# A change to a kernel

A Trainium2 kernel in raw Bass. Each change is traced through the code before it is run; then its result is given, and at the end why.

## The inputs

The reference program's inputs, by name, type and shape:

~~~text
x: float32 [8, 1024, 128]
adj: float32 [8, 1024, 1024]
L0_gnn_W1: float32 [5, 128, 256]
L0_gnn_b1: float32 [5, 256]
L0_gnn_W2: float32 [5, 256, 128]
L0_gnn_b2: float32 [5, 128]
L0_gnn_fusion_w: float32 [5]
L1_gnn_epsilon: float32 []
L1_gnn_W1: float32 [128, 512]
L1_gnn_b1: float32 [512]
L1_gnn_rms_weight: float32 [512]
L1_gnn_W2: float32 [512, 128]
L1_gnn_b2: float32 [128]
L2_gnn_gamma: float32 [128]
L2_gnn_beta: float32 [128]
L2_gnn_W_self: float32 [128, 128]
L2_gnn_W_neigh: float32 [128, 128]
L3_gnn_W: float32 [128, 128]
L3_gnn_b: float32 [128]
~~~

## The kernel

This version passes the check below. Parts that the changes do not touch are left out, as marked.

~~~python
from contextlib import ExitStack
import numpy as np
import concourse.bass as bass
from concourse import mybir
B, N, D, HID = 8, 1024, 128, 512
P = 128
NB = N // P
HB = NB // 2
HALF = N // 2
KH = HID // P
G0, T0, S0 = 5, 2, 32
E0 = 256
N0 = 25
XS = 3
RS = 4
GROUPS = [list(range(25)), [0, 1, 2, 3, 4, 5, 6, 7, 8], [0, 9, 10, 11, 12, 13, 14], [6, 7, 8, 12, 13, 14],
          [3, 4, 5, 9, 10, 11]]
F32 = mybir.dt.float32
F32R = mybir.dt.float32r
ALU = mybir.AluOpType
ACT = mybir.ActivationFunctionType
AX = mybir.AxisListType
def cnt(graph, per_graph, c):
    return graph * per_graph + c
def need(eng, sem, value):
    if isinstance(value, int) and value <= 0:
        return
    eng.wait_ge(sem, value)
def build(nc, t_in, out):
    x_d, adjT_d = t_in["x"], t_in["adjT"]
    x0_d = nc.dram_tensor("x_layer0", (T0, P, D), F32).ap()
    with ExitStack() as ctx:
        def sb(name, shape, dt=F32, where=ctx):
            return where.enter_context(nc.sbuf_tensor(name, shape, dt))
        def sem(name):
            return ctx.enter_context(nc.semaphore(name))
        def bank(name):
            return ctx.enter_context(nc.psum_tensor(name, [P, HALF], F32))
        acc12 = [bank("acc12_0"), bank("acc12_1")]
        acc3 = [bank("acc3_0"), bank("acc3_1")]
        hid = [bank("hid_0"), bank("hid_1")]
        turn = bank("turn")
        mlp = bank("mlp")
        p1_bank = [turn, mlp]
        X = sb("X", [P, XS * N])
# ... lines 46 to 48 left out
        aggH, aggL = v2H, v2L = sb("v2H", [P, N], F32R), sb("v2L", [P, N], F32R)
# ... lines 50 to 72 left out
        stat6 = sb("stat6", [P, HB, 6])
        ln = ["ln1", "ln2a", "ln2b", "ln3"]
        def small(name, *shape):
            return {k: [sb(f"{name}_{k}_{g}", [P, *shape]) for g in range(2)] for k in ln}
# ... lines 77 to 84 left out
        rrms = sb("rrms", [P, 2])
        deg = sb("deg", [P, 16])
        dnz = sb("dnz", [P, 16])
        dz = sb("dz", [P, 16])
# ... lines 89 to 92 left out
        def sb0(name, shape, dt=F32):
            return sb(name, shape, dt, early)
# ... lines 95 to 144 left out
        sc_kept = sem("scales_kept")
        rs_mm, deg_steps, deg_pow = sem("rs_mm"), sem("deg_steps"), sem("deg_pow")
        ln_steps = {k: sem(k + "_steps") for k in ln}
        pow_done = {k: sem(k + "_pow") for k in ln}
        ln_rstd = {k: sem(k + "_rstd") for k in ln}
        relu_done = {k: sem(k + "_relu") for k in ("ln1", "ln2a")}
        h3_done = [sem("h3_done_0"), sem("h3_done_1")]
        vH = {k: sem(f"v{k}_hi") for k in (1, 2, 3)}
# ... lines 153 to 163 left out
        xnT_mm, xnT_copied, p1_mm, p1_copied, p2_mm = (sem(s) for s in ("xnT_mm", "xnT_copied", "p1_mm", "p1_copied", "p2_mm"))
        z_done, xz_done, sp_steps, x2_done = sem("z_done"), sem("x_relu_z"), sem("softplus_steps"), sem("x2_done")
        hT_mm, hT_copied, t3_mm, v3_steps = sem("hT_mm"), sem("hT_copied"), sem("t3_mm"), sem("v3_steps")
        oT_mm, o_scaled, x3_done = sem("oT_mm"), sem("o_scaled"), sem("x3_done")
        stored = [sem("stored_0"), sem("stored_1")]
        def xcols(graph, k0, k):
            return X[:, bass.ds((graph % XS) * N + k0 * D, k * D)]
        def tile_cols(graph, j, c0, c):
            return bass.ds(((graph + 1) % 2) * (NB * N) + j * N + c0, c)
        def blk(ap, k):
            return ap[:, k * D:(k + 1) * D]
        def by_block(ap):
            return ap.rearrange("p (k d) -> p k d", d=D)
        def over_blocks(ap, k=HB):
            return ap[:, :].unsqueeze(1).broadcast_to([P, k, D])
# ... lines 179 to 208 left out
            def load_x(c):
                sp.dma_start(by_block(xcols(c, 0, NB)),
                             x_d[bass.ds(c, 1)].rearrange("a (k p) d -> p (a k) d", p=P)).then_inc(xm_in, 16)
            def load_x0(c):
                sp.wait_ge(xm_in, cnt(c, 16, 16))
                sp.dma_start(xcols(c, 0, 1)[0:N0, :],
                             x0_d.rearrange("t (b n) d -> (t b) n d", n=S0)[bass.ds(c, 1), 0:N0, :]
                             .rearrange("a n d -> (a n) d")).then_inc(x0_in, 16)
            def load_tiles(c, j0, j1):
                for j in range(j0, j1):
                    if j >= RS:
                        sp.wait_ge(lo_ready, cnt(c, NB, (j - RS) // 2 * 2 + 2))
                    elif j == 0 and (not isinstance(c, int) or c):
                        sp.wait_ge(lo_ready, cnt(c - 1, NB, NB))
                        sp.wait_ge(summed, cnt(c - 1, 2 * (NB - 1), 2 * (NB - 1)))
                    sp.dma_start(raw[:, j % RS, :],
                                 adjT_d[bass.ds(c, 1), j * P:(j + 1) * P, :].rearrange("a p n -> p (a n)")
                                 ).then_inc(raw_in[j % RS], 16)
            def store(p):
                for g in range(2):
                    sp.wait_ge(x3_done, cnt(p, 2, g + 1))
                    sp.dma_start(out[bass.ds(p, 1), g * HALF:(g + 1) * HALF, :].rearrange("a (k p) d -> p (a k) d", p=P),
                                 by_block(xcols(p, g * HB, HB))).then_inc(stored[g], 16)
# ... lines 232 to 243 left out
        def _(pe):
            mm = nc.tensor.matmul
            def layer0():
# ... lines 247 to 251 left out
                for tt in range(T0):
                    pe.wait_ge(s0_dve, 8 + tt)
                    m = ma[:, tt, :, :].rearrange("p g n -> p (g n)")
                    mm(acc3[tt][:, :], h0[:, tt, :], m[:, 0:HALF], start=True, stop=True)
                    mm(hid[tt][:, 0:P], h0[:, tt, :], m[:, HALF:], start=True, stop=True).then_inc(s0_pe, 1)
                pe.wait_ge(l0_w, 16)
# ... lines 258 to 288 left out
            def a1_start(j):
                pe.wait_ge(lo_ready, j + 1)
                a_tile(0, acc12, 1, v1H, v1L, j, False)
            def split_mm(dst, sH, sL, mH, mL, start, stop):
                mm(dst, sH, mH, start=start, stop=False)
                mm(dst, sH, mL, start=False, stop=False)
                return mm(dst, sL, mH, start=False, stop=stop)
            def a_tile(graph, acc, which, H, L, j, last_stop):
                first = 1 if which == 1 and isinstance(graph, int) and graph == 0 else 0
                if j == HB or j == first:
                    pe.wait_ge(vH[which], cnt(graph, 2, j // HB + 1))
                    pe.wait_ge(vL[which], cnt(graph, 2, j // HB + 1))
                for g in range(2):
                    last = split_mm(acc[g][:, :], blk(H, j), blk(L, j), adjH[:, tile_cols(graph, j, g * HALF, HALF)],
                                    adjL[:, tile_cols(graph, j, g * HALF, HALF)], j == first, last_stop and j == NB - 1)
                    if last_stop and j == NB - 1 and which == 2:
                        last.then_inc(a2_mm, 1)
                return last
# ... lines 307 to 332 left out
            def phase_q(b, p):
                for s in range(NB + 3):
                    if b is not None and s < NB:
                        if s % HB == 0:
                            pe.wait_ge(agg_lo, cnt(b, 2, s // HB + 1))
                        if s >= 2:
                            pe.wait_ge(weighted, cnt(b, NB, s - 1))
                            pe.wait_ge(squared, cnt(b, NB, s - 1))
                        elif p is not None:
                            pe.wait_ge(z_done, cnt(p, 2, s + 1))
                        split_mm(hid[s % 2][:, :], blk(aggH, s), blk(aggL, s), w1H[:, :], w1L[:, :], True, False)
                        mm(hid[s % 2][:, :], onesR[:, :], b1R[:, :], start=False, stop=True).then_inc(w1_mm, 1)
                    if p is not None and s in (1, 4):
                        layer3_turn(b, p, s // 4)
                    if b is not None and s in (1, 2):
                        if s == 1:
                            pe.wait_ge(summed, cnt(b, 2 * (NB - 1), 2 * (NB - 1)))
                        for k in range((s - 1) * HB, s * HB):
                            last = mm(acc3[1][:, k:k + 1], blk(rowsum, k), ones[:, :], start=True, stop=True)
                        last.then_inc(rs_mm, 1)
                    if p is not None and s in (3, 5):
                        layer3_transform(b, p, s // 2 - 1)
                    if p is not None and b is not None and s >= NB:
                        a3_tiles(p, s - NB, s - NB + 1)
                    if b is not None and 2 <= s <= NB + 1:
                        k = s - 2
                        pe.wait_ge(silu_done, cnt(b, NB, k + 1))
                        if k >= 1:
                            pe.wait_ge(sT_copied, cnt(b, NB, k))
                        elif p is not None:
                            pe.wait_ge(p1_copied, cnt(p, 2, 1))
                        for h in range(KH):
                            last = nc.tensor.transpose(blk(turn, h), blk(u[k % 2], h), ident[:, :])
                        last.then_inc(turn_mm, 1)
                    if b is not None and s >= 3:
                        k = s - 3
                        pe.wait_ge(sT_copied, cnt(b, NB, k + 1))
                        if k >= 1:
                            pe.wait_ge(x1_done, cnt(b, NB, k))
                        elif p is not None:
                            pe.wait_ge(p1_copied, cnt(p, 2, 2))
                        for h in range(KH):
                            last = mm(mlp[:, 0:D], blk(sT, h), blk(w2, h), start=(h == 0), stop=(h == KH - 1))
                        last.then_inc(w2_mm, 1)
            def a3_tiles(p, j0, j1):
                for j in range(j0, j1):
                    if j == 0:
                        pe.wait_ge(v3_steps, cnt(p, 4, 4))
                    a_tile(p, acc3, 3, v3H, v3L, j, True).then_inc(a3_tile, 1)
            def a3_by_halves(p):
                for g in range(2):
                    for j in range(NB):
# ... lines 385 to 387 left out
                        cols = tile_cols(p, j, g * HALF, HALF)
                        last = split_mm(acc3[g][:, :], blk(v3H, j), blk(v3L, j), adjH[:, cols], adjL[:, cols],
                                        j == 0, j == NB - 1)
                        if g == 1 and j == 1:
# ... lines 392 to 394 left out
            def output_turn(p, g):
                pe.wait_ge(o_copied if g == 0 else o_copied2, cnt(p, 1, 1))
                for k in range(HB):
                    last = nc.tensor.transpose(blk(acc3[g], k), blk(colT, g * HB + k), ident[:, :])
                last.then_inc(oT_mm, 1)
            def layer3_turn(b, p, g):
                pe.wait_ge(h3_done[g], cnt(p, 1, 1))
                if g == 0:
                    if b is None:
                        pe.wait_ge(o_scaled, cnt(p - 1, 2, 2))
                else:
                    pe.wait_ge(hT_copied, cnt(p, 2, g))
                for k in range(HB):
                    last = nc.tensor.transpose(blk(acc3[0], k), blk(t[g], k), ident[:, :])
                last.then_inc(hT_mm, 1)
            def layer3_transform(b, p, g):
                pe.wait_ge(hT_copied, cnt(p, 2, g + 1))
                if g == 1:
                    pe.wait_ge(v3_steps, cnt(p, 4, 1))
                elif b is not None:
                    pe.wait_ge(deg_steps, cnt(b, 4, 1))
                else:
                    pe.wait_ge(p1_copied, cnt(p, 2, 2))
                for k in range(HB):
                    last = mm(blk(acc3[1] if b is not None else mlp, k), blk(fT, k), w3[:, :], start=True, stop=True)
                last.then_inc(t3_mm, 1)
            def xn_turn(b, g):
                pe.wait_ge(xn_steps, cnt(b, 4, 2 * g + 2))
                pe.wait_ge(weighted, cnt(b, NB, NB - 1 + g))
                pe.wait_ge(squared, cnt(b, NB, NB - 1 + g))
                for k in range(HB):
                    last = nc.tensor.transpose(blk(hid[g], k), blk(xn, k), ident[:, :])
                last.then_inc(xnT_mm, 1)
            def xn_self(b, g):
                pe.wait_ge(xnT_copied, cnt(b, 2, g + 1))
                if g == 0:
                    pe.wait_ge(sT_copied, cnt(b, NB, NB))
                else:
                    pe.wait_ge(x1_done, cnt(b, NB, NB))
                for k in range(HB):
                    last = mm(blk(p1_bank[g], k), blk(fT, k), wsum[:, :], start=True, stop=True)
                last.then_inc(p1_mm, 1)
# ... lines 437 to 467 left out
        def _(act):
# ... lines 469 to 475 left out
            def split_hi(c, j):
                act.wait_ge(raw_in[j % RS], cnt(c, 16 * (NB // RS), 16 * (j // RS + 1)))
                if j < NB - 2 and (not isinstance(c, int) or c >= 2):
                    act.wait_ge(a3_tile, cnt(c - 2, NB, j + 1))
                if j == 0 and (not isinstance(c, int) or c >= 1):
                    act.wait_ge(deg_steps, cnt(c - 1, 4, 3))
                a(adjH[:, tile_cols(c, j, 0, N)], raw[:, j % RS, :], ACT.Copy,
                  accum_out=deg[:, NB + j:NB + j + 1]).then_inc(hi_ready, 1)
            def layer0():
                split_hi(0, 0)
# ... lines 486 to 490 left out
                for tt in range(T0):
                    act.wait_ge(s0_pe, 2 + tt)
                    a(gt1[:, tt, 0:HALF], acc3[tt][:, :], ACT.Copy)
                    a(gt1[:, tt, HALF:], hid[tt][:, 0:P], ACT.Copy).then_inc(gt1_copied, 1)
                    split_hi(0, 2 + tt)
                for s in range(G0 + 2):
# ... lines 497 to 504 left out
                    if s >= 2:
                        r = s - 2
                        act.wait_ge(out_scaled, r + 1)
                        a(o0[:, 1, :], o0[:, 0, :], ACT.Relu, scale=cw[:, r:r + 1]).then_inc(out_weighted, 1)
                    if s < 2:
                        relu("ln1", 0, s)
                        v_hi(1, v1H, 0, s, relu_done["ln1"], s + 1)
                    if 2 <= s < 2 + NB - RS:
                        split_hi(0, RS + s - 2)
            def first_block():
                act.wait_ge(first_rstd, 1)
                a(blk(t1[0], 0), xcols(0, 0, 1), ACT.Relu, scale=rstd["ln1"][0][:, 0:1],
                  bias=shift["ln1"][0][:, 0:1]).then_inc(first_relu, 1)
                act.wait_ge(first_relu, 1)
                a(v1H[:, 0:D], blk(t1[0], 0), ACT.Copy).then_inc(first_hi, 1)
            def relu(kind, graph, g):
                act.wait_ge(ln_rstd[kind], cnt(graph, 2, g + 1))
                dst = t1[g] if kind == "ln1" else t[g]
                for k in range(HB):
                    last = a(blk(dst, k), xcols(graph, g * HB + k, 1), ACT.Relu, scale=rstd[kind][g][:, k:k + 1],
                             bias=shift[kind][g][:, k:k + 1])
                last.then_inc(relu_done[kind], 1)
            def v_hi(which, H, graph, g, ready, value):
                act.wait_ge(ready, value)
                a(H[:, g * HALF:(g + 1) * HALF], (t1 if which == 1 else t)[g][:, :], ACT.Copy).then_inc(vH[which], 1)
            def phase_p(b, p):
                if p is not None:
                    act.wait_ge(nb_copied2, cnt(p, 1, 1))
                    for g in range(2):
                        act.wait_ge(p1_mm, cnt(p, 2, g + 1))
                        a(z[g][:, :], p1_bank[g][:, :], ACT.Copy).then_inc(p1_copied, 1)
                    a(warm[:, :], ones[:, :], ACT.Exp)
                    if b is not None:
                        for j in range(NB - 2, NB):
                            split_hi(b, j)
                    for g in range(2):
                        act.wait_ge(z_done, cnt(p, 2, g + 1))
                        a(t[g][:, :], z[g][:, :], ACT.Abs).then_inc(sp_steps, 1)
                    for g in range(2):
                        act.wait_ge(sp_steps, cnt(p, 6, 1 + g))
                        a(t[g][:, :], t[g][:, :], ACT.Exp, scale=-1.0).then_inc(sp_steps, 1)
                    for g in range(2):
                        act.wait_ge(sp_steps, cnt(p, 6, 3 + g))
                        a(t[g][:, :], t[g][:, :], ACT.Ln, bias=1.0).then_inc(sp_steps, 1)
                if b is not None:
                    a(warm[:, :], ones[:, :], ACT.Silu)
                    agg_hi_part(b, 0)
                if p is not None:
                    act.wait_ge(ln_steps["ln3"], cnt(p, 6, 3))
                    for k in range(HB):
                        last = a(blk(t[0], k), xcols(p, k, 1), ACT.Relu, bias=negmean["ln3"][0][:, k:k + 1])
                    last.then_inc(h3_done[0], 1)
            def agg_hi_part(b, g):
                act.wait_ge(a1_mm, cnt(b, 2, g + 1))
                a(aggH[:, g * HALF:(g + 1) * HALF], acc12[g][:, :], ACT.Copy).then_inc(agg_hi, 1)
            def phase_q(b, p, c):
                for s in range(NB + 2):
                    if b is not None and s < NB:
                        act.wait_ge(w1_mm, cnt(b, NB, s + 1))
                        if s >= 2:
                            act.wait_ge(msq, cnt(b, NB, s - 1))
                        if not isinstance(b, int) or b or s:
                            act.wait_ge(squared, cnt(b, NB, s))
                        a(junk[:, :], hid[s % 2][:, :], ACT.Square, scale=HID ** -0.5,
                          accum_out=ss[:, s % 2:s % 2 + 1]).then_inc(squared, 1)
                        if s == 1:
                            agg_hi_part(b, 1)
                    if p is not None and s in (1, 4):
                        turn3_copy(p, s // 4)
                    if b is not None and 1 <= s <= NB:
                        k = s - 1
                        act.wait_ge(rms, cnt(b, NB, k + 1))
                        act.wait_ge(weighted, cnt(b, NB, k + 1))
                        a(u[k % 2][:, :], u[k % 2][:, :], ACT.Silu, scale=rrms[:, k % 2:k % 2 + 1]).then_inc(silu_done, 1)
                    if b is not None and 2 <= s <= NB + 1:
                        k = s - 2
                        act.wait_ge(turn_mm, cnt(b, NB, k + 1))
                        if k >= 1:
                            act.wait_ge(w2_mm, cnt(b, NB, k))
                        a(sT[:, :], turn[:, :], ACT.Copy).then_inc(sT_copied, 1)
                    if b is not None and s == NB:
                        relu("ln2a", b, 0)
            def turn3_copy(p, g):
                act.wait_ge(hT_mm, cnt(p, 2, g + 1))
                if g == 1:
                    act.wait_ge(t3_mm, cnt(p, 2, 1))
                else:
                    act.wait_ge(p1_mm, cnt(p, 2, 2))
                a(fT[:, :], acc3[0][:, :], ACT.Copy).then_inc(hT_copied, 1)
            def phase_r(b, p, c):
                if c is not None:
                    for j in range(3):
                        split_hi(c, j)
                if b is not None:
                    v_hi(2, v2H, b, 0, v2_scaled, cnt(b, 2, 1))
                    relu("ln2a", b, 1)
                if c is not None:
                    split_hi(c, 3)
                if p is not None:
                    act.wait_ge(a3_tile, cnt(p, NB, NB if b is not None else 1))
                    a(colT[:, 0:HALF], acc3[0][:, :], ACT.Copy).then_inc(o_copied, 1)
                if b is not None:
                    act.wait_ge(xnT_mm, cnt(b, 2, 1))
                    if p is not None:
                        act.wait_ge(t3_mm, cnt(p, 2, 2))
                    a(fT[:, :], hid[0][:, :], ACT.Copy).then_inc(xnT_copied, 1)
                if b is not None:
                    v_hi(2, v2H, b, 1, v2_scaled, cnt(b, 2, 2))
                if c is not None:
                    for j in range(4, NB - 2):
                        split_hi(c, j)
                    for g in range(2):
                        relu("ln1", c, g)
                    for g in range(2):
                        v_hi(1, v1H, c, g, relu_done["ln1"], cnt(c, 2, g + 1))
                if b is not None:
                    act.wait_ge(xnT_mm, cnt(b, 2, 2))
                    act.wait_ge(p1_mm, cnt(b, 2, 1))
                    a(fT[:, :], hid[1][:, :], ACT.Copy).then_inc(xnT_copied, 1)
                    act.wait_ge(a2_mm, cnt(b, 2, 1))
                    if p is not None:
                        act.wait_ge(oT_mm, cnt(p, 2, 2))
                    a(colT[:, 0:HALF], acc12[0][:, :], ACT.Copy).then_inc(nb_copied, 1)
            layer0()
            first_block()
            phase_p(0, None)
            phase_q(0, None, 1)
            phase_r(0, None, 1)
            with act.Fori(1, B - 1) as i:
                phase_p(i, i - 1)
                phase_q(i, i - 1, i + 1)
                phase_r(i, i - 1, i + 1)
            phase_p(B - 1, B - 2)
            phase_q(B - 1, B - 2, None)
            phase_r(B - 1, B - 2, None)
            phase_p(None, B - 1)
            phase_q(None, B - 1, None)
            phase_r(None, B - 1, None)
        @block.vector
        def _(dve):
            v = nc.vector
            def setup():
                v.memset(ones[:, :], 1.0)
                v.memset(rms_eps[:, :], 1e-6)
                v.memset(power[:, :], -0.5).then_inc(const_ready, 1)
            def layer0():
                dve.wait_ge(l0_in, 16 * 3)
                i2 = ident[:, :].unsqueeze(1).broadcast_to([P, T0, P])
                v.tensor_tensor(adj0, adj0, i2, ALU.add).then_inc(s0_dve, 1)
                for tt in range(T0):
                    last = v.bn_stats(st0[:, tt, :], xr[:, tt, :])
                last.then_inc(s0_dve, 1)
                v.tensor_reduce(fmx[:, 0:1], fus[:, :], AX.X, ALU.max).then_inc(s0_dve, 1)
                dve.wait_ge(s0_dve, 3)
                for tt in range(T0):
                    v.bn_aggr(mv0[:, tt, :], st0[:, tt, :])
                v.tensor_scalar(fmx[:, 1:2], fmx[:, 0:1], -1.0, None, ALU.mult).then_inc(s0_dve, 1)
                dve.wait_ge(s0_dve, 4)
                v.tensor_scalar(ve0[:, :], mv0[:, :, 1], 1e-5, None, ALU.add).then_inc(s0_dve, 1)
                dve.wait_ge(s0_pe, 1)
                v.tensor_tensor(dg0[:, 0, :].rearrange("p (t g) -> p t g", g=G0),
                                acc12[0][:, 0:T0 * G0].rearrange("p (t g) -> p t g", g=G0),
                                member.unsqueeze(1).broadcast_to([P, T0, G0]), ALU.mult).then_inc(s0_own, 1)
                dve.wait_ge(s0_own, 1)
                v.tensor_scalar(dg0[:, 1, :], dg0[:, 0, :], 0.0, None, ALU.not_equal)
                v.tensor_scalar(dg0[:, 2, :], dg0[:, 0, :], 0.0, None, ALU.is_equal).then_inc(s0_own, 1)
                dve.wait_ge(s0_own, 2)
                v.tensor_tensor(dg0[:, 2, :], dg0[:, 2, :], dg0[:, 0, :], ALU.add).then_inc(s0_dve, 1)
                dve.wait_ge(s0_pool, 1)
                for tt in range(T0):
                    last = v.tensor_scalar(h0[:, tt, :], xr[:, tt, :], mv0[:, tt, 0:1], rs0[:, tt:tt + 1],
                                           ALU.subtract, ALU.mult)
                last.then_inc(s0_dve, 1)
                dve.wait_ge(s0_pool, 2)
                v.tensor_tensor(di0[:, :], dg0[:, 3, :], dg0[:, 1, :], ALU.mult).then_inc(s0_own, 1)
                dve.wait_ge(s0_own, 3)
                for tt in range(T0):
                    v.tensor_tensor(ma[:, tt, :, :], adj0[:, tt, :].unsqueeze(1).broadcast_to([P, G0, P]),
                                    di0[:, tt * G0:(tt + 1) * G0].unsqueeze(2).broadcast_to([P, G0, P]), ALU.mult
                                    ).then_inc(s0_dve, 1)
                dve.wait_ge(s0_act, 1)
                v.reciprocal(fsum[:, 1:2], fsum[:, 0:1]).then_inc(s0_own, 1)
                dve.wait_ge(s0_own, 4)
                v.scalar_tensor_tensor(cw[:, :], fex[:, :], fsum[:, 1:2], member, ALU.mult, ALU.mult
                                       ).then_inc(s0_dve, 1)
                dve.wait_ge(xm_in, 16)
                for g in range(2):
                    stats("ln1", 0, g, xsrc(0, g))
                split_lo(0, 0)
                dve.wait_ge(l0_b, 16)
                for s in range(G0 + 2):
                    if s < G0:
                        dve.wait_ge(c1_mm, s + 1)
                        need(dve, g2_mm, s - 1)
                        for tt in range(T0):
                            q = tt * G0 + s
                            cols = slice(tt * E0, (tt + 1) * E0)
                            last = v.scalar_tensor_tensor(h10[:, s % 2, cols], hid[s % 2][:, cols], di0[:, q:q + 1],
                                                          b10[:, s * E0:(s + 1) * E0], ALU.mult, ALU.add)
                        last.then_inc(c1_scaled, 1)
                    if s >= 2:
                        r = s - 2
                        dve.wait_ge(out_mm, r + 1)
                        need(dve, out_weighted, r)
                        for tt in range(T0):
                            q = tt * G0 + r
                            last = v.scalar_tensor_tensor(o0[:, 0, tt * D:(tt + 1) * D], blk(mlp, tt), di0[:, q:q + 1],
                                                          b20[:, r * D:(r + 1) * D], ALU.mult, ALU.add)
                        last.then_inc(out_scaled, 1)
                    if s < RS - 1:
                        split_lo(0, s + 1)
                    if s in (3, 4):
                        v_lo(1, v1H, v1L, 0, s - 3)
                    if s >= 5:
                        weights(s - 3)
                    if s >= 2:
                        dve.wait_ge(out_weighted, r + 1)
                        v.tensor_tensor(in0[:, 0:T0 * D], in0[:, 0:T0 * D], o0[:, 1, :], ALU.add).then_inc(x0_added, 1)
                        if 3 <= s < G0 + 1:
                            split_lo(0, RS + s - 3)
                        dve.wait_ge(x0_added, r + 1)
            def first_block():
                v.tensor_copy(xcols(0, 0, 1)[0:N0, :], xr[0:N0, 0, :]).then_inc(x0_in, 16)
                dve.wait_ge(x0_in, 16)
                v.bn_stats(stat6[:, 0, :], xcols(0, 0, 1)).then_inc(first_steps, 1)
                dve.wait_ge(first_steps, 1)
                v.bn_aggr(mv["ln1"][0][:, 0, :], stat6[:, 0, :]).then_inc(first_steps, 1)
                dve.wait_ge(first_steps, 2)
                v.tensor_scalar(negmean["ln1"][0][:, 0:1], mv["ln1"][0][:, 0, 0:1], -1.0, None, ALU.mult)
                v.tensor_scalar(veps["ln1"][0][:, 0:1], mv["ln1"][0][:, 0, 1:2], 1e-5, None, ALU.add
                                ).then_inc(first_steps, 1)
                split_lo(0, NB - 1)
                weights(4)
                weights(5)
                dve.wait_ge(first_hi, 1)
                v.tensor_tensor(v1L[:, 0:D], blk(t1[0], 0), v1H[:, 0:D].bitcast(F32), ALU.subtract).then_inc(first_lo, 1)
            def weights(step):
                if step == 2:
                    dve.wait_ge(w_in, 16 * 5)
                    v.tensor_tensor(wsum[:, :], wself[:, :], wneigh, ALU.add)
                    v.tensor_copy(w1H[:, :], w1[:, :])
                    v.tensor_scalar(epsI[:, :], ident[:, :], eps[:, 0:1], None, ALU.mult)
                    v.tensor_copy(b1hi[:, :], b1r2[:, :])
                    v.tensor_copy(onesR[:, :], ones[0:2, :].broadcast_to([2, P])).then_inc(const_ready, 1)
                    return
                dve.wait_ge(const_ready, step - 1)
                if step == 3:
                    v.tensor_copy(epsH[:, :], epsI[:, :])
                    v.tensor_tensor(w1L[:, :], w1[:, :], w1H[:, :].bitcast(F32), ALU.subtract).then_inc(const_ready, 1)
                elif step == 4:
                    v.tensor_tensor(b1lo[:, :], b1r2[:, :], b1hi[:, :].bitcast(F32), ALU.subtract)
                    v.tensor_tensor(epsL[:, :], epsI[:, :], epsH[:, :].bitcast(F32), ALU.subtract).then_inc(const_ready, 1)
                elif step == 5:
                    v.tensor_scalar(b1lo[:, :], b1lo[:, :], ident[0:2, 1:2], None, ALU.mult).then_inc(const_ready, 1)
                elif step == 6:
                    v.scalar_tensor_tensor(b1R[:, :], b1hi[:, :].bitcast(F32), ident[0:2, 0:1], b1lo[:, :],
                                           ALU.mult, ALU.add).then_inc(const_ready, 1)
            def split_lo(c, j):
                dve.wait_ge(hi_ready, cnt(c, NB, j + 1))
                if j < RS and j % 2:
                    dve.wait_ge(summed, cnt(c, 2 * (NB - 1), 2 * j))
                cols = tile_cols(c, j, 0, N)
                v.tensor_tensor(adjL[:, cols], raw[:, j % RS, :], adjH[:, cols].bitcast(F32), ALU.subtract
                                ).then_inc(lo_ready, 1)
            def stats(kind, graph, g, source):
                steps = ln_steps[kind]
                v.tensor_copy(tick[:, 0:1], power[:, 0:1])
                for k in range(HB):
                    last = v.bn_stats(stat6[:, k, :], source(k))
                last.then_inc(steps, 1)
                dve.wait_ge(steps, cnt(graph, 6, 3 * g + 1))
                v.tensor_copy(tick[:, 1:2], power[:, 0:1])
                for k in range(HB):
                    last = v.bn_aggr(mv[kind][g][:, k, :], stat6[:, k, :])
                last.then_inc(steps, 1)
                dve.wait_ge(steps, cnt(graph, 6, 3 * g + 2))
                v.tensor_scalar(negmean[kind][g][:, :], mv[kind][g][:, :, 0], -1.0, None, ALU.mult)
                v.tensor_scalar(veps[kind][g][:, :], mv[kind][g][:, :, 1], 1e-5, None, ALU.add).then_inc(steps, 1)
            def v_lo(which, H, L, graph, g):
                dve.wait_ge(vH[which], cnt(graph, 2, g + 1))
                cols = slice(g * HALF, (g + 1) * HALF)
                v.tensor_tensor(L[:, cols], (t1 if which == 1 else t)[g][:, :], H[:, cols].bitcast(F32), ALU.subtract).then_inc(vL[which], 1)
            def xsrc(graph, g):
                return lambda k: xcols(graph, g * HB + k, 1)
            def tsrc(g):
                return lambda k: blk(t[g], k)
            def degrees(b):
                dve.wait_ge(rs_mm, cnt(b, 2, 2))
                v.tensor_copy(deg[:, 0:NB], acc3[1][:, 0:NB]).then_inc(deg_steps, 1)
                dve.wait_ge(deg_steps, cnt(b, 4, 1))
                dve.wait_ge(hi_ready, cnt(b, NB, NB))
                v.tensor_scalar(dz[:, :], deg[:, :], 0.0, None, ALU.is_equal)
                v.tensor_scalar(dnz[:, 0:NB], deg[:, 0:NB], 0.0, None, ALU.not_equal)
                v.tensor_scalar(dnz[:, NB:], deg[:, NB:], 0.0, -1.0, ALU.not_equal, ALU.mult).then_inc(deg_steps, 1)
                dve.wait_ge(deg_steps, cnt(b, 4, 2))
                v.tensor_tensor(dsafe[:, :], deg[:, :], dz[:, :], ALU.add).then_inc(deg_steps, 1)
            def agg_lo_part(b, g):
                dve.wait_ge(agg_hi, cnt(b, 2, g + 1))
                cols = slice(g * HALF, (g + 1) * HALF)
                v.tensor_tensor(aggL[:, cols], acc12[g][:, :], aggH[:, cols].bitcast(F32), ALU.subtract).then_inc(agg_lo, 1)
            def degrees_end(b):
                dve.wait_ge(deg_pow, cnt(b, 1, 1))
                v.tensor_tensor(sc_b[:, :], dpow[:, :], dnz[:, :], ALU.mult).then_inc(deg_steps, 1)
            def phase_p(b, p, c):
                if p is not None:
                    v.tensor_copy(sc_p[:, :], sc_b[:, :]).then_inc(sc_kept, 1)
                    dve.wait_ge(sc_kept, cnt(p, 1, 1))
                    for g in range(2):
                        dve.wait_ge(p1_copied, cnt(p, 2, g + 1))
                        dve.wait_ge(p2_mm, cnt(p, 2, g + 1))
                        for k in range(HB):
                            n = g * HB + k
                            last = v.scalar_tensor_tensor(blk(z[g], k), blk(hid[g], k), sc_p[:, NB + n:NB + n + 1],
                                                          blk(z[g], k), ALU.mult, ALU.add)
                        last.then_inc(z_done, 1)
                        dve.wait_ge(z_done, cnt(p, 2, g + 1))
                        v.scalar_tensor_tensor(xcols(p, g * HB, HB), z[g][:, :], 0.0, xcols(p, g * HB, HB),
                                               ALU.max, ALU.add).then_inc(xz_done, 1)
                    if b is not None:
                        for j in range(NB - 2, NB):
                            split_lo(b, j)
                if c is not None:
                    for g in range(2):
                        stats_1(c, g)
                if p is not None:
                    for g in range(2):
                        if b is not None and g == 1:
                            agg_lo_part(b, 0)
                        dve.wait_ge(sp_steps, cnt(p, 6, 5 + g))
                        v.tensor_tensor(xcols(p, g * HB, HB), xcols(p, g * HB, HB), t[g][:, :], ALU.add
                                        ).then_inc(x2_done, 1)
                        dve.wait_ge(x2_done, cnt(p, 2, g + 1))
                        stats("ln3", p, g, xsrc(p, g))
                elif b is not None:
                    agg_lo_part(b, 0)
            def phase_q(b, p, c):
                for s in range(NB + 3):
                    if b is not None and s < NB:
                        dve.wait_ge(w1_mm, cnt(b, NB, s + 1))
                        if s >= 2:
                            dve.wait_ge(turn_mm, cnt(b, NB, s - 1))
                        dve.wait_ge(squared, cnt(b, NB, s + 1))
                        v.tensor_tensor(u[s % 2][:, :], hid[s % 2][:, :], wrms[:, :], ALU.mult).then_inc(weighted, 1)
                        if s == 1:
                            agg_lo_part(b, 1)
                    if b is not None and s == 2:
                        degrees(b)
                    if b is not None and s >= 3:
                        k = s - 3
                        dve.wait_ge(w2_mm, cnt(b, NB, k + 1))
                        if k == 0:
                            dve.wait_ge(xb2, cnt(b, 1, 1))
                        v.tensor_tensor(xcols(b, k, 1), xcols(b, k, 1), mlp[:, 0:D], ALU.add).then_inc(x1_done, 1)
                    if p is not None and s == 2:
                        for k in range(HB):
                            last = v.tensor_scalar(blk(t[1], k), xcols(p, HB + k, 1), mv["ln3"][1][:, k, 0:1], 0.0,
                                                   ALU.subtract, ALU.max)
                        last.then_inc(h3_done[1], 1)
                    if p is not None and s in (3, 5):
                        g = s // 2 - 1
                        dve.wait_ge(pow_done["ln3"], cnt(p, 2, g + 1))
                        dve.wait_ge(t3_mm, cnt(p, 2, g + 1))
                        for k in range(HB):
                            bank3 = acc3[1] if b is not None else mlp
                            last = v.scalar_tensor_tensor(blk(t[g], k), blk(bank3, k), rstd["ln3"][g][:, k:k + 1],
                                                          b3bc, ALU.mult, ALU.add)
                        last.then_inc(v3_steps, 1)
                        dve.wait_ge(v3_steps, cnt(p, 4, 2 * g + 1))
                        for k in range(HB):
                            n = g * HB + k
                            last = v.tensor_scalar(blk(t[g], k), blk(t[g], k), sc_p[:, n:n + 1], None, ALU.mult)
                        last.then_inc(v3_steps, 1)
                    if p is not None and s in (4, 6):
                        g = s // 2 - 2
                        dve.wait_ge(v3_steps, cnt(p, 4, 2 * g + 2))
                        v.tensor_copy(v3H[:, g * HALF:(g + 1) * HALF], t[g][:, :]).then_inc(vH[3], 1)
                        v_lo(3, v3H, v3L, p, s // 2 - 2)
                    if b is not None and s == HB + 3:
                        dve.wait_ge(x1_done, cnt(b, NB, HB))
                        stats("ln2a", b, 0, xsrc(b, 0))
                    if b is not None and s == NB + 1:
                        xn_norm(b, 0)
            def xn_norm(b, g):
                dve.wait_ge(relu_done["ln2a"], cnt(b, 2, g + 1))
                stats("ln2b", b, g, tsrc(g))
                for k in range(HB):
                    last = v.scalar_tensor_tensor(blk(t[g], k), blk(t[g], k), mv["ln2b"][g][:, k, 0:1], gam[:, :],
                                                  ALU.subtract, ALU.mult)
                last.then_inc(xn_steps, 1)
            def xn_end(b, g):
                dve.wait_ge(pow_done["ln2b"], cnt(b, 2, g + 1))
                dve.wait_ge(xn_steps, cnt(b, 4, 2 * g + 1))
                if g == 1:
                    dve.wait_ge(xnT_mm, cnt(b, 2, 1))
                    dve.wait_ge(v2_scaled, cnt(b, 2, 1))
                for k in range(HB):
                    last = v.scalar_tensor_tensor(blk(xn, k), blk(t[g], k), rstd["ln2b"][g][:, k:k + 1], bet[:, :],
                                                  ALU.mult, ALU.add)
                last.then_inc(xn_steps, 1)
            def xn_scale(b, g):
                dve.wait_ge(xn_steps, cnt(b, 4, 2 * g + 2))
                for k in range(HB):
                    n = g * HB + k
                    last = v.tensor_scalar(blk(t[g], k), blk(xn, k), sc_b[:, n:n + 1], None, ALU.mult)
                last.then_inc(v2_scaled, 1)
            def output(b, p, g):
                dve.wait_ge(oT_mm, cnt(p, 2, g + 1))
                if b is not None:
                    dve.wait_ge(turn_mm, cnt(b, NB, NB))
                s_in = sc_p[:, g * HB:(g + 1) * HB].unsqueeze(2).broadcast_to([P, HB, D])
                v.scalar_tensor_tensor(by_block(z[g][:, :]), by_block(acc3[g][:, :]), 0.0, s_in,
                                       ALU.max, ALU.mult).then_inc(o_scaled, 1)
                dve.wait_ge(o_scaled, cnt(p, 2, g + 1))
                v.tensor_tensor(xcols(p, g * HB, HB), xcols(p, g * HB, HB), z[g][:, :], ALU.add
                                ).then_inc(x3_done, 1)
            def phase_r(b, p, c):
                if b is not None:
                    degrees_end(b)
                    xn_end(b, 0)
                    xn_scale(b, 0)
                    dve.wait_ge(x1_done, cnt(b, NB, NB))
                    stats("ln2a", b, 1, xsrc(b, 1))
                if b is not None:
                    v_lo(2, v2H, v2L, b, 0)
                if c is not None:
                    split_lo(c, 0)
                    split_lo(c, 1)
                if b is not None:
                    xn_norm(b, 1)
                if b is None:
                    output(b, p, 0)
                if p is not None:
                    dve.wait_ge(a3_tile, cnt(p, NB, NB if b is not None else 2))
                    v.tensor_copy(colT[:, HALF:], acc3[1][:, :]).then_inc(o_copied2, 1)
                if b is not None:
                    xn_end(b, 1)
                    xn_scale(b, 1)
                if c is not None:
                    split_lo(c, 2)
                if b is not None:
                    v_lo(2, v2H, v2L, b, 1)
                if c is not None:
                    split_lo(c, 3)
                if p is not None and b is not None:
                    output(b, p, 0)
                if c is not None:
                    split_lo(c, 4)
                if p is not None:
                    output(b, p, 1)
                if c is not None:
                    split_lo(c, 5)
                    v_lo(1, v1H, v1L, c, 0)
                if b is not None:
                    dve.wait_ge(a2_mm, cnt(b, 2, 2))
                    if p is not None:
                        dve.wait_ge(oT_mm, cnt(p, 2, 2))
                    v.tensor_copy(colT[:, HALF:], acc12[1][:, :]).then_inc(nb_copied2, 1)
                if c is not None:
                    v_lo(1, v1H, v1L, c, 1)
            def stats_1(c, g):
                if g == 0:
                    dve.wait_ge(x0_in, cnt(c, 16, 16))
                stats("ln1", c, g, xsrc(c, g))
            setup()
            layer0()
            first_block()
            weights(6)
            phase_p(0, None, 1)
            phase_q(0, None, 1)
            phase_r(0, None, 1)
            with dve.Fori(1, B - 1) as i:
                phase_p(i, i - 1, i + 1)
                phase_q(i, i - 1, i + 1)
                phase_r(i, i - 1, i + 1)
            phase_p(B - 1, B - 2, None)
            phase_q(B - 1, B - 2, None)
            phase_r(B - 1, B - 2, None)
            phase_p(None, B - 1, None)
            phase_q(None, B - 1, None)
            phase_r(None, B - 1, None)
        @block.gpsimd
        def _(pool):
            gp = nc.gpsimd
            def pw(dst, src, n):
                return gp.tensor_tensor(dst, src, power[:, 0:n], ALU.pow)
            def add_rows(c, j):
                for h in range(2):
                    add_half(c, j, h)
            def add_half(c, j, h):
                cols = slice(h * HALF, (h + 1) * HALF)
                if h == 0:
                    pool.wait_ge(raw_in[j % RS], cnt(c, 16 * (NB // RS), 16 * (j // RS + 1)))
                if j == 1:
                    if h == 0:
                        pool.wait_ge(raw_in[0], cnt(c, 16 * (NB // RS), 16))
                        if not isinstance(c, int) or c >= 1:
                            pool.wait_ge(rs_mm, cnt(c - 1, 2, 2))
                    first = raw[:, 0, cols]
                else:
                    pool.wait_ge(summed, cnt(c, 2 * (NB - 1), 2 * (j - 2) + h + 1))
                    first = rowsum[:, cols]
                gp.tensor_tensor(rowsum[:, cols], first, raw[:, j % RS, cols], ALU.add).then_inc(summed, 1)
            def rstd_of(kind, graph, g):
                pool.wait_ge(ln_steps[kind], cnt(graph, 6, 3 * g + 3))
                pw(rstd[kind][g][:, :], veps[kind][g][:, :], HB).then_inc(pow_done[kind], 1)
                if kind in ("ln2b", "ln3"):
                    return
                pool.wait_ge(pow_done[kind], cnt(graph, 2, g + 1))
                gp.tensor_tensor(shift[kind][g][:, :], negmean[kind][g][:, :], rstd[kind][g][:, :], ALU.mult
                                 ).then_inc(ln_rstd[kind], 1)
            def phase_p(b, p, c):
                if b is not None and p is not None:
                    for j in range(NB - 2, NB):
                        add_rows(b, j)
                if c is not None:
                    rstd_of("ln1", c, 0)
                    rstd_of("ln1", c, 1)
                if p is not None:
                    rstd_of("ln3", p, 0)
                    if b is None:
                        rstd_of("ln3", p, 1)
            def phase_q(b, p, c):
                for s in range(NB):
                    if b is not None:
                        pool.wait_ge(squared, cnt(b, NB, s + 1))
                        if s >= 2:
                            pool.wait_ge(silu_done, cnt(b, NB, s - 1))
                        e = s % 2
                        gp.tensor_tensor(sse[:, e:e + 1], ss[:, e:e + 1], rms_eps[:, :], ALU.add).then_inc(msq, 1)
                        pool.wait_ge(msq, cnt(b, NB, s + 1))
                        pw(rrms[:, e:e + 1], sse[:, e:e + 1], 1).then_inc(rms, 1)
                    if b is not None and p is not None and s == 0:
                        rstd_of("ln3", p, 1)
                    if c is not None and 2 <= s:
                        add_half(c, s // 2, s % 2)
                if b is not None:
                    rstd_of("ln2a", b, 0)
                    pool.wait_ge(deg_steps, cnt(b, 4, 3))
                    pw(dpow[:, :], dsafe[:, :], 2 * NB).then_inc(deg_pow, 1)
            def phase_r(b, p, c):
                if b is not None:
                    rstd_of("ln2b", b, 0)
                    rstd_of("ln2a", b, 1)
                    rstd_of("ln2b", b, 1)
                if c is not None:
                    for j in range(RS, NB - 2):
                        add_rows(c, j)
                    plus_b2(c)
            def plus_b2(c):
                pool.wait_ge(relu_done["ln1"], cnt(c, 2, 2))
                gp.tensor_tensor(by_block(xcols(c, 0, NB)), by_block(xcols(c, 0, NB)), over_blocks(b2bc, NB), ALU.add
                                 ).then_inc(xb2, 1)
# ... lines 1057 to 1085 left out
def kernel(**inputs):
    import concourse.bacc as bacc
    from concourse.bass_utils import run_bass_kernel_spmd as run
    def laid(a):
        return np.ascontiguousarray(a)
# ... lines 1091 to 1117 left out
    t_in = {k[3:]: nc.dram_tensor(k, a.shape, F32, kind="ExternalInput").ap() for k, a in arrays.items()}
    out = nc.dram_tensor("out", x.shape, F32, kind="ExternalOutput").ap()
# ... lines 1120 to 1122 left out
~~~

## The check

Each version is built for the chip and then run in the instruction-level simulator with its race detector on. The run must end, and the outputs must be finite and agree with the reference within bounds. A version can fail by a data race, a semaphore race, a deadlock, NaN or inf, wrong values, a read of memory that it has not written, or a refusal by the build. The simulator fills memory that was never written with NaN and refuses most reads of bytes that still belong to an earlier tile.

## Change 1, to the kernel above

~~~diff
--- before.py
+++ after.py
@@ -597,9 +597,10 @@
                         split_hi(c, j)
                 if b is not None:
                     v_hi(2, v2H, b, 0, v2_scaled, cnt(b, 2, 1))
-                    relu("ln2a", b, 1)
                 if c is not None:
                     split_hi(c, 3)
+                if b is not None:
+                    relu("ln2a", b, 1)
                 if p is not None:
                     act.wait_ge(a3_tile, cnt(p, NB, NB if b is not None else 1))
                     a(colT[:, 0:HALF], acc3[0][:, :], ACT.Copy).then_inc(o_copied, 1)
@@ -789,8 +790,6 @@
             def tsrc(g):
                 return lambda k: blk(t[g], k)
             def degrees(b):
-                dve.wait_ge(rs_mm, cnt(b, 2, 2))
-                v.tensor_copy(deg[:, 0:NB], acc3[1][:, 0:NB]).then_inc(deg_steps, 1)
                 dve.wait_ge(deg_steps, cnt(b, 4, 1))
                 dve.wait_ge(hi_ready, cnt(b, NB, NB))
                 v.tensor_scalar(dz[:, :], deg[:, :], 0.0, None, ALU.is_equal)
@@ -817,6 +816,7 @@
                             last = v.scalar_tensor_tensor(blk(z[g], k), blk(hid[g], k), sc_p[:, NB + n:NB + n + 1],
                                                           blk(z[g], k), ALU.mult, ALU.add)
                         last.then_inc(z_done, 1)
+                    for g in range(2):
                         dve.wait_ge(z_done, cnt(p, 2, g + 1))
                         v.scalar_tensor_tensor(xcols(p, g * HB, HB), z[g][:, :], 0.0, xcols(p, g * HB, HB),
                                                ALU.max, ALU.add).then_inc(xz_done, 1)
@@ -830,6 +830,7 @@
                     for g in range(2):
                         if b is not None and g == 1:
                             agg_lo_part(b, 0)
+                        dve.wait_ge(xz_done, cnt(p, 2, g + 1))
                         dve.wait_ge(sp_steps, cnt(p, 6, 5 + g))
                         v.tensor_tensor(xcols(p, g * HB, HB), xcols(p, g * HB, HB), t[g][:, :], ALU.add
                                         ).then_inc(x2_done, 1)
@@ -839,6 +840,9 @@
                     agg_lo_part(b, 0)
             def phase_q(b, p, c):
                 for s in range(NB + 3):
+                    if b is not None and s == 2:
+                        dve.wait_ge(rs_mm, cnt(b, 2, 2))
+                        v.tensor_copy(deg[:, 0:NB], acc3[1][:, 0:NB]).then_inc(deg_steps, 1)
                     if b is not None and s < NB:
                         dve.wait_ge(w1_mm, cnt(b, NB, s + 1))
                         if s >= 2:
@@ -939,11 +943,10 @@
                 if b is not None:
                     xn_end(b, 1)
                     xn_scale(b, 1)
+                if b is not None:
+                    v_lo(2, v2H, v2L, b, 1)
                 if c is not None:
                     split_lo(c, 2)
-                if b is not None:
-                    v_lo(2, v2H, v2L, b, 1)
-                if c is not None:
                     split_lo(c, 3)
                 if p is not None and b is not None:
                     output(b, p, 0)
~~~

### Trace

1. Hunks in order.
 - ACT `phase_r`: `relu("ln2a", b, 1)` moves behind `split_hi(c, 3)`. Touches t[1], X, adjH, raw[3], deg[:, NB+3], `relu_done`, `hi_ready`.
 - DVE `degrees`: the `rs_mm` wait and the copy acc3[1] -> deg leave it.
 - DVE `phase_p`: the z loop splits in two. Touches z, hid, X, `z_done`, `xz_done`.
 - DVE `phase_p`: new wait on `xz_done` before the x2 add.
 - DVE `phase_q`: the deg copy now opens s == 2.
 - DVE `phase_r`: `v_lo(2, ..., b, 1)` moves ahead of `split_lo(c, 2)`. Touches v2L (also aggL), t[1], `vL[2]`, `lo_ready`.

2. ACT move, inputs of `split_hi(c, 3)`. It waits `raw_in[3]` >= cnt(c, 32, 16), and for c >= 2 `a3_tile` >= cnt(c-2, 8, 4). Could the tile arrive only after relu 1? Pool's `phase_q` runs `add_half(c, s // 2, s % 2)` for s = 2..7, so at s = 6 it already waits for raw[3]. `rstd_of("ln2a", b, 0)` comes after that, so raw[3] landed before phase R's chain began.

3. Does PE need relu 1 before its fourth a3 tile? PE phase_r is partly left out, but DVE gives a bound: after `xn_norm(b, 1)` it waits `a3_tile` >= cnt(p, 8, 8) before `xn_end(b, 1)`. `xn_turn(b, 1)` therefore must follow all a3 tiles in the passing PE order. Second-half a2 tiles need `vH[2]` = 2, which ACT gives only behind its own `a3_tile` wait for 8. `xn_self(b, 0)` needs `xnT_copied`, also behind that wait. What relu 1 releases before these waits is `ln_steps` for Pool, whose next work is the rstd values and rows 4, 5. No cycle closes.

4. Memory for the same move. relu 1 writes t[1] later; `xn_norm(b, 1)` still waits `relu_done["ln2a"]` >= 2b+2. `split_hi(c, 3)` writes neither t nor X. Its deg column 11 was last read by `degrees(b)`, and `split_hi(c, 0)` waited `deg_steps` >= 4b+3. With b or c None the guards leave a legal sequence.

5. Deg copy. DVE s == 2 waits `rs_mm` >= 2b+2 before it produces `weighted` number 3. Does PE need that number first? PE at s = 2 waits `weighted` >= 8b+1 and `squared` >= 8b+1, both from s = 0, issues `w1_mm` 3, then the row sums k = 4..7 with `last.then_inc(rs_mm, 1)`. `turn_mm` and `w2_mm` work stands after it. At s = 1, `layer3_turn` needs `h3_done[0]`, set by ACT at the end of phase P, and `summed` comes from Pool's phase P. The wait is met.

6. Bank and semaphore of that copy. The next PE write to acc3[1] in this phase is `layer3_transform(b, p, 0)` at s = 3, behind `deg_steps` >= 4b+1; the read follows `rs_mm` 2. `degrees(b)` still begins with the wait for 4b+1, so the read of deg after its write is fenced. The increments remain 1, 2, 3 in phase Q and 4 in `degrees_end`. For b None neither part runs; for b = 0 the copy runs once, before the call.

7. The z split. New order: z(0), z(1), X(0), X(1). z(1) waits `p1_copied` 2p+2 and `p2_mm` 2p+2. In this phase ACT's z[1] copy waits only `nb_copied2` and `p1_mm`. The visible PE code never waits for `xz_done`; the p2 matmuls are in omitted lines and nothing printed ties them to X. X(0) waits `z_done` >= 2p+1, X(1) 2p+2. ACT's Abs reads z[g] only, so both sides read. hid[0] is rewritten by PE after `z_done` 2p+1, when DVE may read hid[1]: another bank.

8. Is the x2 add now too near the X add? The Trainium skill (VectorE page) says the DRAIN does not secure a same-engine read after write without a semaphore. The line `dve.wait_ge(xz_done, cnt(p, 2, g + 1))` supplies one: two increments per graph, 2p+1 then 2p+2, both already issued. p = 0 wants 1 and 2, p = 7 wants 15 and 16. This closes the hazard even where `stats_1` is absent.

9. DVE `v_lo(2, ..., b, 1)`. It waits `vH[2]` >= 2b+2. ACT reaches that after `split_hi(c, 3)`, relu 1, `a3_tile` 8, `xnT_mm` 1, `t3_mm` 2 and `v2_scaled` 2. DVE has already passed `a3_tile` 8 and, inside `xn_end(b, 1)`, `xnT_mm` 2b+1; `xn_scale(b, 1)` is issued. None needs `lo_ready` 3 of c, and raw[3] was settled in step 2. The old aggL half was read by the w1 matmuls, finished at `w1_mm` 8b+8.

10. `split_lo(c, 2)` and `split_lo(c, 3)` stay in order behind it; tile 3 waits `summed` 14c+6, produced in Pool's phase Q. SP's tiles 4 and 5 need only `lo_ready` 2 of c, tiles 6 and 7 need 4, and ACT asks for tile 4 only after `v_hi(2, ..., 1)`.

11. Weighing: no operand, shape or count changes illegally. The riskiest new access is the x2 add's read of X after the delayed X add, closed by the new `xz_done` wait; the earlier `rs_mm` wait is met by PE's s = 2 block. The unseen PE lines leave a small remainder. The forecast is a pass.

Verdict before the run: it passes the check (chance of passing: 93 in 100).

### Result

The version passed the check.

## Why change 1 passed

A near version failed with a data race:

~~~text
RaceCondition: Single-core race (core 0)
READ(X) without proper synchronization with prior op WRITE(X) which is DVE instruction #1433, but this READ is only synchronized with DVE instructions through #1432.
Prior Instruction I-3361 : DVE TensorScalarPtr wait:S[z_done]>=13 out=[dt.float32@X_set:[[3072, 128], [1, 512]]] in=[dt.float32@u_0_set:[[512, 128], [1, 512]], 0, dt.float32@X_set:[[3072, 128], [1, 512]]] op0=AluOpType.max reverse0=False op1=AluOpType.add reverse1=False apply_transpose=False is_tensor_scalar_addr=False is_scalar_tensor_tensor=True is_tensor_tensor_scan=False negate_second_output=False  update:S[x_relu_z]++1
[cut]
~~~

From that version to this one:

~~~diff
--- before.py
+++ after.py
@@ -831,4 +831,5 @@
                         if b is not None and g == 1:
                             agg_lo_part(b, 0)
+                        dve.wait_ge(xz_done, cnt(p, 2, g + 1))
                         dve.wait_ge(sp_steps, cnt(p, 6, 5 + g))
                         v.tensor_tensor(xcols(p, g * HB, HB), xcols(p, g * HB, HB), t[g][:, :], ALU.add
~~~

The weak place is the softplus addition in DVE `phase_p`, which reads X after the clamp has updated X. Before the change the order was z(0), X(0), z(1), X(1), so the wait for the second `z_done` also covered X(0), an earlier operation on DVE. The change makes it z(0), z(1), X(0), X(1). The second `z_done` now comes from an instruction before X(0). ACT's `sp_steps` results depend on z, so they prove nothing about X either.

The near version shows this. Its unsynchronized write waits `z_done` >= 13 = 2*6+1, so it is X(0) for p = 6. The reader is covered only through #1432, likely the last z(1) instruction, and the write is #1433. The message does not print the reader; it is likely the g = 0 addition. With p = 6 there, b = 7 and c is None, so `stats_1`, whose waits on later DVE work would cover X(0), does not run.

The added `dve.wait_ge(xz_done, cnt(p, 2, g + 1))` asks for 13 and 14 at p = 6 and is met by the X writes themselves. The rule, taken from the message, is that the checker wants a DVE read synchronized with the earlier DVE write. The VectorE page also says the DRAIN alone does not make such a read safe, but that one intervening DVE op removes the measured effect. X(1) and two `split_lo` calls intervene, so chip harm is unproven (not run).

The trace in hindsight. Step 8 decided it: it named the addition's read of X, the new wait, its counts 1 and 2 up to 15 and 16, and the case without `stats_1`. Step 11 ranked that access as the riskiest, and the near run confirms it. Step 8 did not say that the old order covered X(0) through the second `z_done`. Steps 3 and 7 rested partly on left-out PE lines; the pass settles, for the simulator, the open doubt about `p2_mm` and about the a3 order.

To carry over. When a loop of produce, wait, update is split in two, check which later wait covered the update through a younger increment on the same engine. Test it in the last iterations too, where optional work with its own waits drops out.
